# A Mamba selective-scan layer followed by a mixture-of-experts layer

A Trainium2 kernel in raw Bass, and a series of changes to it. Each change is traced through the code, then its result is given.

The Mamba part walks over pairs of sequences, with 16 scan items per pair. For each item the scalar engine writes decay factors into one of three PSUM buffers of `da`, Pool forms the input term in a ring of eight `states` slots, and the vector engine scans the two. Each scan result is multiplied by C, on Pool for the items in `ON_POOL` and on the vector engine otherwise, and the tensor engine sums the products with `fold` matmuls while it projects later pairs through `mp`. The sync engine spreads B, C, delta and delta times u over the partitions by DMA, double-buffered by pair parity. Every engine runs its own instruction stream, and counting semaphores such as `scan_done`, `hc_dve`, `hc_pool`, `sum_done` and `mp_free` order them; the expert layer afterwards works in the same way.

## The inputs

The reference program's inputs, by name, type and shape:

~~~text
L0_attn_x: float32 [32, 256, 128]
L0_attn_in_proj_w: float32 [128, 512]
L0_attn_conv_w: float32 [256, 1, 3]
L0_attn_conv_b: float32 [256]
L0_attn_x_proj_w: float32 [256, 288]
L0_attn_dt_proj_w: float32 [256, 256]
L0_attn_dt_proj_b: float32 [256]
L0_attn_out_proj_w: float32 [256, 128]
L0_attn_A_log: float32 [256, 16]
L0_attn_D_param: float32 [256]
L0_ffn_gate_w: float32 [16, 128]
L0_ffn_Wg: float32 [16, 256, 128]
L0_ffn_Wu: float32 [16, 256, 128]
L0_ffn_Wd: float32 [16, 128, 256]
L0_ffn_Ws_g: float32 [256, 128]
L0_ffn_Ws_u: float32 [256, 128]
L0_ffn_Ws_d: float32 [128, 256]
~~~

## The kernel

This version passes the check below. Parts that the changes do not touch are left out, as marked.

~~~python
from contextlib import ExitStack
import numpy as np
import concourse.bass as bass
from concourse import mybir
F32 = mybir.dt.float32
BF16 = mybir.dt.bfloat16
ALU = mybir.AluOpType
ACT = mybir.ActivationFunctionType
AX = mybir.AxisListType
P = 128
EPS = 1e-5
LOG = "natural_log"
LOG_EXP = "natural_log_exp_and_others"
def build(nc, a, out):
    B, S, DM = a["x"].shape
    TOK = B * S
    TILES = TOK // P
    DI = a["w_z"].shape[1]
    H2 = DI // P
    NG = DI // 64
    NSP = 8
    PAIRS = B // 2
    N = 2 * S
    CH = N // P
    STEPS = H2 * 4
    ITEMS = 2 * STEPS
    SPI = 2
    x_v = a["x"].rearrange("b (c p) d -> p (b c) d", p=P)
    out_v = out.rearrange("b (c p) d -> p (b c) d", p=P)
    bc_rows = nc.dram_tensor("bc_rows", (2, 32, N), F32, kind="Internal").ap()
    with ExitStack() as top:
        def sb(name, shape, dt=F32, ctx=top):
            return ctx.enter_context(nc.sbuf_tensor(name, shape, dt))
        def sem(name, ctx=top):
            return ctx.enter_context(nc.semaphore(name))
        X = sb("X", [P, TILES, DM])
# ... lines 37 to 43 left out
        O = xhT[:, :, 0:S].rearrange("p b (c d) -> p b c d", d=DM)
        x_back = [sem(f"x_back{i}") for i in range(2)]
        mamba(nc, a, X, xhT, O, ident, stats, mv, lnv, rstd, eps, x_v, bc_rows, x_back,
              dict(B=B, S=S, DM=DM, TILES=TILES, DI=DI, H2=H2, NG=NG, NSP=NSP, PAIRS=PAIRS, N=N,
                   CH=CH, STEPS=STEPS, ITEMS=ITEMS, SPI=SPI))
        experts(nc, a, X, O, xhT, ident, eps, out_v, x_back, dict(B=B, S=S, DM=DM, TILES=TILES))
def mamba(nc, a, X, xhT, O, ident, stats, mv, lnv, rstd, eps, x_v, bc_rows, x_back, k):
    B, S, DM, TILES, DI, H2, NG = (k[n] for n in ("B", "S", "DM", "TILES", "DI", "H2", "NG"))
    NSP, PAIRS, N, CH, STEPS, ITEMS, SPI = (
        k[n] for n in ("NSP", "PAIRS", "N", "CH", "STEPS", "ITEMS", "SPI"))
    RING = 8
    LAG = 4
    SP1 = S + 2
    with ExitStack() as ctx:
        def sb(name, shape, dt=F32):
            return ctx.enter_context(nc.sbuf_tensor(name, shape, dt))
        def sem(name):
            return ctx.enter_context(nc.semaphore(name))
# ... lines 62 to 68 left out
        decay = sb("decay", [P, NG * NSP])
        dskip = sb("dskip", [P, H2])
        neg_ident = sb("neg_ident", [P, P])
        zeros = sb("zeros", [P, 2 * SPI, 1])
        skip_diag = sb("skip_diag", [P, H2, P])
        fold = sb("fold", [P, 64])
        uz = sb("uz", [P, 2, 4, N])
# ... lines 76 to 84 left out
        da = ctx.enter_context(nc.psum_tensor("da", [P, 3, SPI, N], F32))
        yp = ctx.enter_context(nc.psum_tensor("yp", [P, N], F32))
        mp = ctx.enter_context(nc.psum_tensor("mp", [P, N], F32))
# ... lines 88 to 95 left out
        QT, QP = TILES // 4, PAIRS // 4
        small = [(w_u, "w_u"), (w_z[:], "w_z"), (conv_b[:], "conv_b"), (w_xdT, "w_xdT"), (w_dt, "w_dt"),
                 (w_bc[:], "w_bc"), (dt_b[:], "dt_b"), (w_out[:], "w_out"), (decay[:], "a_log"), (dskip[:], "dskip")]
        SMALL = 16 * len(small)
# ... lines 100 to 131 left out
        sp_log = sem("sp_log")
        sp_lost = sem("sp_lost")
        sp_sum = sem("sp_sum")
        zeros_set = sem("zeros_set")
        delta_ready = sem("delta_ready")
        du_ready = sem("du_ready")
        rows_out = [sem(f"rows_out{i}") for i in range(2)]
        b_in = [sem(f"b_in{i}") for i in range(2)]
        c_in = [sem(f"c_in{i}") for i in range(2)]
        dup_in = [[sem(f"dup_in{i}{h}") for h in range(H2)] for i in range(2)]
        block = ctx.enter_context(nc.Block())
        DELTA0, DELTA1, OUT, BC, Z0, Z1, CONV0, CONV1 = range(8)
        BEFORE = (CONV0, CONV1, DELTA0, DELTA1, BC, Z0, Z1)
        before = BEFORE.index
        def place(n, stage):
            if is_at(n, 0):
                return 9 + stage - (stage > OUT)
            if is_at(n, PAIRS - 1):
                return 8 * n + 6
            return 8 * n + 8 + stage
# ... lines 152 to 158 left out
        def item(i):
            return i // 8, SPI * (i % 8 // 2), i % 2
        ON_POOL = (1, 4, 7, 10, 13)
        POOL_C = len(ON_POOL)
        DVE_C = ITEMS - POOL_C
        BUFFER = (0, 1, 2, 0, 1, 2, 0, 2, 0, 2, 0, 1, 2, 0, 1, 2)
        SOFT, SOFT_FIRST, BEFORE_SOFT, AFTER_SOFT = 1, 2, 4, 11
        def on_pool(i):
            return i in ON_POOL
        def pool_c(n, i):
            return POOL_C * n + sum(j <= i for j in ON_POOL)
        def dve_c(n, i):
            return DVE_C * n + i + 1 - sum(j <= i for j in ON_POOL)
        def user_before(i):
            j = i - 1
            while BUFFER[j % ITEMS] != BUFFER[i]:
                j -= 1
            return j
        def soft(m):
            return da[:, SOFT_FIRST if is_at(m, 0) else SOFT]
        def first_columns(v):
            return v.rearrange("p h (b t) -> p (h b) t", b=2)[:, :, 0:1]
        def rows_count(m):
            return before(BC) + 1 if is_at(m, 0) else 8 * m + 4
        @block.tensor
        def _(pe):
            def project(stage, m, par, no):
# ... lines 186 to 217 left out
            def sums(m, par, step):
                h, q = step // 4, step % 4
                if q == 0:
                    if not (is_at(m, 0) and h == 0):
                        pe.wait_ge(gate_done, 2 * m + h)
                    nc.tensor.matmul(yp[:], skip_diag[:, h, :], uz[:, 1 - par, 2 + h, :], start=True, stop=False,
                                     skip_group_check=True)
                pe.wait_ge(hc_dve, dve_c(m, 2 * step + 1))
                if on_pool(2 * step) or on_pool(2 * step + 1):
                    pe.wait_ge(hc_pool, pool_c(m, 2 * step + 1))
                for s in range(SPI):
                    for i in range(2):
                        last = nc.tensor.matmul(yp[64 * i:64 * i + 64, :], fold[:], states[:, (2 * step + i) % RING, s, :],
                                                start=False, stop=(q == 3 and s == SPI - 1), skip_group_check=True)
                last.then_inc(sum_done, 1)
            def softplus(m):
                pe.wait_ge(sp_lost, m + 1)
                for h in range(H2):
                    nc.tensor.matmul(soft(m)[:, h, :], neg_ident[:], logx[:, h, :], start=False, stop=False,
                                     skip_group_check=True)
                    last = nc.tensor.matmul(soft(m)[:, h, :], neg_ident[:], relux[:, h, :], start=False, stop=True,
                                            skip_group_check=True)
                last.then_inc(sp_sum, 1)
            def turn(q):
                for n in range(QP * q, QP * q + QP):
                    pe.wait_ge(xh_ready, CH * (n + 1))
                    if n >= 4:
                        pe.wait_ge(tp_free, n - 3)
                    for c in range(CH):
                        last = nc.tensor.transpose(tp[:, n % 4, c * P:(c + 1) * P], xh[:, n % 4, c, :], ident[:])
# ... lines 248 to 252 left out
            pe.wait_ge(pads_ready, 2)
            pe.wait_ge(tp_free, 1)
            project(CONV0, 0, 0, before(CONV0))
            project(CONV1, 0, 0, before(CONV1))
# ... lines 257 to 272 left out
            for no, stage in enumerate((CONV0, CONV1)):
                project(stage, 1, 1, len(BEFORE) + no)
            pe.wait_ge(tp_free, PAIRS)
            def body(n, par, uses, first, last):
                for s in range(STEPS):
                    if s == 0 and not first:
                        sums(n - 1, 1 - par, STEPS - 1)
                    if s in (1, 2):
                        sums(n, par, s - 1)
                    no = place(n, s)
                    if s == OUT:
                        if not first:
                            output(n - 1, 1 - par, no)
                    elif s in (CONV0, CONV1):
                        if not is_at(n, PAIRS - 2, PAIRS - 1):
                            project(s, n + 2, par, no)
                    elif not last:
                        project(s, n + 1, 1 - par, no)
                    if s > 2:
                        sums(n, par, s - 1)
                    if s == 3 and not last:
                        softplus(n + 1)
            over_pairs(pe, body)
            sums(PAIRS - 1, (PAIRS - 1) % 2, STEPS - 1)
            output(PAIRS - 1, (PAIRS - 1) % 2, 8 * (PAIRS - 1) + 7)
        @block.scalar
        def _(act):
            def free(n, i):
                if on_pool(i):
                    act.wait_ge(scan_done, ITEMS * n + i + 1)
                else:
                    act.wait_ge(hc_dve, dve_c(n, i))
            def decays(n, par, uses, first, last, i):
                h, s0, g = item(i)
                factors = da[:, BUFFER[i]]
                if i in (0, 8):
                    act.wait_ge(dup_in[par][i // 8], 64 * uses + 64)
                j = user_before(i)
                if not (first and j < 0):
                    if i == AFTER_SOFT and not last:
                        act.wait_ge(du_ready, n + 2)
                    elif j >= 0:
                        free(n, j)
                    else:
                        free(n - 1, j + ITEMS)
                if (first and j < 0) or i == AFTER_SOFT or not on_pool(j % ITEMS):
                    nc.scalar.activation(first_columns(factors), zeros[:], ACT.Copy)
                src = dup[:, par, 0, h, g, :].rearrange("p (b t) -> p b t", b=2)
                for s in range(SPI):
                    col = (2 * h + g) * NSP + s0 + s
                    ins = nc.scalar.activation(factors[:, s, :].rearrange("p (b t) -> p b t", b=2)[:, :, 1:S], src[:, :, 1:S],
                                               ACT.Exp, scale=decay[:, col:col + 1])
                ins.then_inc(da_ready, 1)
            def evacuate(stage, m, par, no):
                act.wait_ge(mp_ready, no + 1)
                if stage in (CONV0, CONV1):
                    h = stage - CONV0
                    last = nc.scalar.activation(uz[:, 1 - par, 2 + h, :], mp[:], ACT.Identity, bias=conv_b[:, h:h + 1])
                elif stage in (Z0, Z1):
                    last = nc.scalar.activation(uz[:, par, stage - Z0, :], mp[:], ACT.Copy)
                elif stage in (DELTA0, DELTA1):
                    h = stage - DELTA0
                    nc.scalar.activation(absx[:, h, :], mp[:], ACT.Abs, bias=dt_b[:, h:h + 1])
                    last = nc.scalar.activation(relux[:, h, :], mp[:], ACT.Relu, bias=dt_b[:, h:h + 1])
                elif stage == OUT:
                    last = nc.scalar.activation(O[:, bass.ds(2 * m, 2)], mp[:].rearrange("p (b c d) -> p b c d", b=2, d=DM),
                                                ACT.Copy)
                last.then_inc(mp_free, 1)
            def negative_exp(m, no):
                act.wait_ge(mp_free, no + 1)
                nc.scalar.activation(absx, absx, ACT.Exp, scale=-1.0).then_inc(sp_exp, 1)
            def log(m):
                if not is_at(m, 0):
                    free(m - 1, BEFORE_SOFT)
                act.wait_ge(sp_exp, m + 1)
                nc.scalar.activation(soft(m), absx, ACT.Identity, bias=1.0).then_inc(sp_one, 1)
                act.wait_ge(sp_one, m + 1)
                nc.scalar.activation(logx[:], soft(m), ACT.Ln).then_inc(sp_log, 1)
            def softplus(m):
                act.wait_ge(sp_sum, m + 1)
                nc.scalar.activation(delta, soft(m), ACT.Copy, scale=-1.0).then_inc(delta_ready, 1)
            def parts(m, par, uses, no):
                act.wait_ge(mp_ready, no + 1)
                if not is_at(m, 0):
                    act.wait_ge(rows_out[1 - par], 16 * (uses + par))
                nc.scalar.activation(bcf[:], mp[0:32, :], ACT.Copy).then_inc(mp_free, 1)
            def inverse(part, t0, t1):
                act.wait_ge(mv_ready, t1)
                nc.scalar.activation(lnv[:, t0:t1], mv[:, t0:t1, 1], ACT.Ln, bias=eps[:, 0:1]).then_inc(ln_ready, 1)
                act.wait_ge(ln_ready, part + 1)
                nc.scalar.activation(rstd[:, t0:t1], lnv[:, t0:t1], ACT.Exp, scale=-0.5).then_inc(rstd_ready, 1)
            def turned(q):
                for n in range(QP * q, QP * q + QP):
                    act.wait_ge(tp_ready, n + 1)
                    nc.scalar.activation(xhT[:, 2 * n:2 * n + 2, 1:S + 1], tp[:, n % 4, :].rearrange("p (b t) -> p b t", b=2),
                                         ACT.Copy).then_inc(tp_free, 1)
            for tile, name in small:
                act.dma_start(tile, a[name]).then_inc(w_loaded, 16)
            act.dma_start(conv_rows, a["conv_w"].unsqueeze(0).broadcast_to([P, 3, DI])).then_inc(conv_loaded, 16)
            act.wait_ge(eps_ready, 1)
            inverse(0, 0, QT)
            act.wait_ge(decay_ready, 1)
            nc.scalar.activation(decay[:], decay[:], ACT.Exp).then_inc(exp_ready, 1)
            turned(0)
            act.wait_ge(w_loaded, SMALL)
# ... lines 378 to 381 left out
            act.wait_ge(wp_ready, 1)
            nc.scalar.activation(w_delta[:], wp[:, :, 0:DI], ACT.Copy).then_inc(wd_ready, 1)
            nc.scalar.preload_act_table_set(LOG_EXP)
            inverse(1, QT, TILES)
# ... lines 386 to 394 left out
            evacuate(Z1, 0, 0, before(Z1))
            turned(3)
            evacuate(CONV0, 1, 1, len(BEFORE))
            act.wait_ge(tp_free, PAIRS)
            act.wait_ge(decay_ready, 2)
            act.wait_ge(zeros_set, 1)
            def body(n, par, uses, first, last):
                nxt = uses + par if not isinstance(n, int) else (n + 1) // 2
                for s in range(STEPS):
# ... lines 404 to 408 left out
                    if s == 0:
# ... lines 410 to 412 left out
                        else:
                            evacuate(CONV1, n + 1, 1 - par, 8 if first else 8 * n + 7)
                            act.wait_ge(mp_free, 9 if first else 8 * n + 8)
                            nc.scalar.activation(uz[:, par, :, :], uz[:, par, :, :], ACT.Silu).then_inc(silu_done, 1)
                        nc.scalar.preload_act_table_set(LOG_EXP)
                    elif s == OUT + 1:
                        if not first:
                            evacuate(OUT, n - 1, 1 - par, no)
                    elif s == CONV0 + 1:
                        if not is_at(n, PAIRS - 2, PAIRS - 1):
                            evacuate(CONV0, n + 2, par, no)
                    elif last:
                        pass
                    elif s == BC + 1:
                        softplus(n + 1)
                        parts(n + 1, 1 - par, nxt, no)
                    else:
                        if s == DELTA0 + 1:
                            act.wait_ge(dup_in[par][1], 64 * uses + 64)
                        evacuate(s - 1, n + 1, 1 - par, no)
                        if s == DELTA1 + 1:
# ... lines 434 to 438 left out
        def _(pool):
            def times_c(n, par, uses, i):
                s0 = item(i)[1]
                if i == ON_POOL[0]:
                    pool.wait_ge(c_in[par], 32 * uses + 32)
                pool.wait_ge(scan_done, ITEMS * n + i + 1)
                nc.gpsimd.tensor_tensor(states[:, i % RING], states[:, i % RING], c_dup[:, par, s0:s0 + SPI, :], ALU.mult
                                        ).then_inc(hc_pool, 1)
            nc.gpsimd.memset(ident[:], 0.0).then_inc(id_zero, 1)
            pool.wait_ge(id_zero, 1)
            nc.gpsimd.affine_select(out=ident[:], in_=ident[:], compare_op=ALU.not_equal, fill=1.0,
                                    base=0, pattern=[[-1, P]], channel_multiplier=1).then_inc(id_ready, 1)
            nc.gpsimd.memset(xhT[:, :, 0:1], 0.0).then_inc(pads_ready, 1)
            nc.gpsimd.memset(xhT[:, :, SP1 - 1:SP1], 0.0).then_inc(pads_ready, 1)
            nc.gpsimd.memset(zeros[:], 0.0).then_inc(zeros_set, 1)
            def body(n, par, uses, first, last):
                for i in range(ITEMS):
                    h, s0, g = item(i)
                    if i in (0, 8):
                        pool.wait_ge(dup_in[par][h], 64 * uses + 64)
                    if i == 0:
                        pool.wait_ge(b_in[par], 32 * uses + 32)
                    if i % 2 == 0 and not (first and i < RING):
                        pool.wait_ge(sum_done, STEPS * n + (i - RING) // 2 + 1)
                    nc.gpsimd.tensor_tensor(states[:, i % RING], b_dup[:, par, s0:s0 + SPI, :],
                                            dup[:, par, 1, h, g, :].unsqueeze(1).broadcast_to([P, SPI, N]),
                                            ALU.mult).then_inc(dbu_ready, 1)
                    if on_pool((i - LAG) % ITEMS):
                        if i >= LAG:
                            times_c(n, par, uses, i - LAG)
                        elif not first:
                            times_c(n - 1, 1 - par, 0, i - LAG + ITEMS)
            over_pairs(pool, body)
            for i in ON_POOL:
                if i >= ITEMS - LAG:
                    times_c(PAIRS - 1, (PAIRS - 1) % 2, 0, i)
        @block.vector
        def _(dve):
            def times_c(n, par, i):
                s0 = item(i)[1]
                dve.wait_ge(scan_done, ITEMS * n + i + 1)
                nc.vector.tensor_tensor(states[:, i % RING], da[:, BUFFER[i]], c_dup[:, par, s0:s0 + SPI, :], ALU.mult
                                        ).then_inc(hc_dve, 1)
            def lost(m):
                dve.wait_ge(sp_log, m + 1)
                nc.vector.scalar_tensor_tensor(soft(m), soft(m), -1.0, absx, ALU.add, ALU.subtract).then_inc(sp_lost, 1)
            def inputs(m, par):
                dve.wait_ge(delta_ready, m + 1)
                nc.vector.scalar_tensor_tensor(dd[:, 1], soft(m), -1.0, uz[:, 1 - par, 2:4, :], ALU.mult, ALU.mult
                                               ).then_inc(du_ready, 1)
            def gate(n, par, h):
                dve.wait_ge(sum_done, STEPS * n + 4 * h + 4)
                if h == 0:
                    dve.wait_ge(silu_done, n + 2)
# ... lines 493 to 508 left out
            dve.wait_ge(x_in[0], 16)
            statistics(0, QT)
            dve.wait_ge(w_loaded, SMALL)
            nc.vector.tensor_scalar(decay[:], decay[:], 60.0, None, ALU.min).then_inc(decay_ready, 1)
            dve.wait_ge(conv_loaded, 16)
            nc.vector.tensor_tensor(w_conv[:], conv_rows, w_u.unsqueeze(1).broadcast_to([P, 3, DI]), ALU.mult
                                    ).then_inc(wc_ready, 1)
            dve.wait_ge(id_ready, 1)
            for h in range(H2):
                nc.vector.tensor_scalar(skip_diag[:, h, :], ident[:], dskip[:, h:h + 1], None, ALU.mult).then_inc(skip_ready, 1)
            nc.vector.tensor_scalar(neg_ident[:], ident[:], -1.0, None, ALU.mult).then_inc(skip_ready, 1)
            nc.vector.tensor_tensor(fold[:], ident[:, 0:64], ident[:, 64:P], ALU.add).then_inc(skip_ready, 1)
            dve.wait_ge(rstd_ready, 1)
            norm(0)
            dve.wait_ge(exp_ready, 1)
            nc.vector.tensor_scalar(decay[:], decay[:], -1.0, None, ALU.mult).then_inc(decay_ready, 1)
            for i in range(1, 4):
                dve.wait_ge(x_in[i], 16)
# ... lines 527 to 533 left out
            def body(n, par, uses, first, last):
                for i in range(ITEMS):
                    ring, factors = states[:, i % RING], da[:, BUFFER[i]]
                    dve.wait_ge(da_ready, ITEMS * n + i + 1)
                    dve.wait_ge(dbu_ready, ITEMS * n + i + 1)
                    to = ring if on_pool(i) else factors
                    nc.vector.tensor_tensor_scan(to.rearrange("p s t -> p (s t)"), factors.rearrange("p s t -> p (s t)"),
                                                 ring.rearrange("p s t -> p (s t)"),
                                                 0.0, ALU.mult, ALU.add).then_inc(scan_done, 1)
                    if i == 0 and not first:
                        times_c(n - 1, 1 - par, ITEMS - 1)
                    if i == 1:
                        dve.wait_ge(c_in[par], 32 * uses + 32)
                    if i and not on_pool(i - 1):
                        times_c(n, par, i - 1)
                    if i == 3 and not first:
                        gate(n - 1, 1 - par, 1)
                    if i == 6 and not last:
                        lost(n + 1)
                    if i == 9 and not last:
                        inputs(n + 1, 1 - par)
                    if i == 11:
                        gate(n, par, 0)
# ... lines 557 to 561 left out
        def _(sp):
            def spread(m, par, uses):
                rows = bc_rows[par].rearrange("(k s) n -> k s n", k=4)
                def broadcast(dst, first, arrived):
                    for sh in range(2):
                        sp.dma_start(dst[64 * sh:64 * sh + 64], rows[first + sh].unsqueeze(0).broadcast_to([64, NSP, N])
                                     ).then_inc(arrived, 16)
                def channels(h):
                    for g in range(2):
                        for sh in range(2):
                            sp.dma_start(dup[64 * sh:64 * sh + 64, par, :, h, g, :],
                                         dd[64 * g:64 * g + 64, :, h]).then_inc(dup_in[par][h], 16)
                if not is_at(m, 0, 1):
                    sp.wait_ge(b_in[par], 32 * uses)
                    sp.wait_ge(c_in[par], 32 * uses)
                    sp.wait_ge(dbu_ready, ITEMS * m - ITEMS)
                    sp.wait_ge(da_ready, ITEMS * m - ITEMS)
                sp.wait_ge(mp_free, rows_count(m))
                sp.dma_start(bc_rows[par], bcf[:]).then_inc(rows_out[par], 16)
                sp.wait_ge(rows_out[par], 16 * uses + 16)
                broadcast(b_dup[:, par], 2, b_in[par])
                sp.wait_ge(du_ready, m + 1)
                channels(0)
                if is_at(m, 0, 1):
                    sp.wait_ge(xh_ready, TILES // 2 * (m + 1))
                else:
                    sp.wait_ge(hc_pool, POOL_C * (m - 1))
                    sp.wait_ge(hc_dve, DVE_C * m - DVE_C)
                broadcast(c_dup[:, par], 0, c_in[par])
                channels(1)
            for i in range(4):
                if i == 1:
                    sp.wait_ge(w_loaded, SMALL)
                sp.dma_start(X[:, i * QT:(i + 1) * QT, :], x_v[:, i * QT:(i + 1) * QT, :]).then_inc(x_in[i], 16)
            spread(0, 0, 0)
            spread(1, 1, 0)
            with sp.Fori(0, (PAIRS - 2) // 2) as j:
                spread(2 * j + 2, 0, j + 1)
                spread(2 * j + 3, 1, j + 1)
            for i in range(2):
                sp.wait_ge(rows_out[i], 16 * PAIRS // 2)
                sp.wait_ge(b_in[i], 32 * PAIRS // 2)
                sp.wait_ge(c_in[i], 32 * PAIRS // 2)
            for i in range(2):
                half = slice(i * TILES // 2, (i + 1) * TILES // 2)
                sp.wait_ge(hc_dve, DVE_C * (PAIRS - 1 + i))
                sp.wait_ge(hc_pool, POOL_C * (PAIRS - 1 + i))
                sp.dma_start(X[:, half, :], x_v[:, half, :]).then_inc(x_back[i], 16)
def experts(nc, a, X, O, xhT, ident, eps, out_v, x_back, k):
    B, S, DM, TILES = (k[n] for n in ("B", "S", "DM", "TILES"))
    E, F = a["wgT"].shape[1:]
    CAP = int(S * 2.0 / E)
    FH = F // P
    PAIRS, N, CH = B // 2, 2 * S, 2 * S // P
    GB = P // E
    GROUPS = B // GB
    SLOTS = E * CAP
    EG = SLOTS // P
    Y = O
    with ExitStack() as ctx:
        def sb(name, shape, dt=F32, c=ctx):
            return c.enter_context(nc.sbuf_tensor(name, shape, dt))
        def ps(name, shape, c):
            return c.enter_context(nc.psum_tensor(name, shape, F32))
        def sems(c, *names):
            return [c.enter_context(nc.semaphore(n)) for n in names]
# ... lines 628 to 640 left out
        slot_w = sb("slot_w", [P, EG, GROUPS, GB])
        def normed(dve, dst, t):
            return nc.vector.tensor_scalar(dst, X[:, bass.ds(t, 1), :], mvf[:, bass.ds(t, 1), 0], rstdf[:, bass.ds(t, 1)],
                                           ALU.subtract, ALU.mult)
        with ExitStack() as c:
            G4 = 4
            GP, GT = PAIRS // G4, TILES // G4
# ... lines 648 to 664 left out
            L = sb("L", [P, TILES, E], c=c)
# ... lines 666 to 688 left out
            LAST = range(PAIRS - GP, PAIRS)
            @block.sync
            def _(sp):
                for tile, name in ((gate_wT, "gate_wT"), (wsgT, "wsgT"), (wsuT, "wsuT"), (wsdT, "wsdT")):
                    sp.dma_start(tile[:], a[name]).then_inc(wf_loaded, 16)
            @block.gpsimd
            def _(pool):
                nc.gpsimd.memset(mask_e[:], 0.0).then_inc(ones_set, 1)
                nc.gpsimd.memset(mask_b[:], 1.0).then_inc(ones_set, 1)
                nc.gpsimd.iota(i_t[:], pattern=[[1, S]], base=0, channel_multiplier=0).then_inc(iota_ready, 1)
                nc.gpsimd.iota(i_p[:], pattern=[[P, 2]], base=0, channel_multiplier=1).then_inc(iota_ready, 1)
                pool.wait_ge(ones_set, 2)
                nc.gpsimd.affine_select(out=mask_b[:], in_=mask_b[:], compare_op=ALU.is_ge, fill=0.0, base=0,
                                        pattern=[[-E, GB]], channel_multiplier=1).then_inc(masks_ready, 1)
                pool.wait_ge(masks_ready, 1)
                nc.gpsimd.affine_select(out=mask_b[:], in_=mask_b[:], compare_op=ALU.is_ge, fill=0.0, base=E - 1,
                                        pattern=[[E, GB]], channel_multiplier=-1).then_inc(masks_ready, 1)
                for n in range(GB):
                    if n:
                        pool.wait_ge(masks_ready, n + 2)
                    nc.gpsimd.affine_select(out=mask_e[:], in_=mask_e[:], compare_op=ALU.not_equal, fill=1.0,
                                            base=-E * n, pattern=[[-1, E]], channel_multiplier=1).then_inc(masks_ready, 1)
                for half in range(2):
                    pool.wait_ge(x_back[half], 16)
                    with pool.Fori(half * PAIRS // 2, (half + 1) * PAIRS // 2) as n:
                        pool.wait_ge(on_ready, CH * n + CH)
                        gx = X[:, bass.ds(CH * n, CH), :].rearrange("p (b c) d -> p b c d", c=2)
                        nc.gpsimd.tensor_tensor(gx, gx, O[:, bass.ds(2 * n, 2)], ALU.add).then_inc(x_ready, 1)
                for g in range(GROUPS):
                    pool.wait_ge(found, GROUPS * (CAP // 8 - 1) + g + 1)
                    nc.gpsimd.tensor_tensor(w_x[:, g].rearrange("p (e c) -> p e c", e=E), me,
                                            best[:, g].unsqueeze(1).broadcast_to([P, E, CAP]), ALU.mult).then_inc(w_expanded, 1)
            @block.scalar
            def _(act):
                def inverse(g, mvt, r, l, ready, l_ready, r_ready):
                    act.wait_ge(ready, 2 * g + 2)
                    nc.scalar.activation(lno[:, l, bass.ds(g * GT, GT)], mvt[:, bass.ds(g * GT, GT), 1], ACT.Ln,
                                         scale=1.0 / P, bias=eps[:, 0:1]).then_inc(l_ready, 1)
                    act.wait_ge(l_ready, g + 1)
                    nc.scalar.activation(r[:, bass.ds(g * GT, GT)], lno[:, l, bass.ds(g * GT, GT)], ACT.Exp,
                                         scale=-0.5).then_inc(r_ready, 1)
                def inverse_o(g):
                    inverse(g, mvo, rstdo, 0, mo_ready, lo_ready, ro_ready)
                def inverse_x(g):
                    inverse(g, mvf, rstdf, 1, mx_ready, lx_ready, rx_ready)
                def turned(n, i):
                    act.wait_ge(tp_ready, n + 1)
                    if not is_at(n, 0, 1, 2, 3):
                        act.wait_ge(up_ready, FH * (n - 3))
                    nc.scalar.activation(hT[:, i, :], tp[:], ACT.Copy).then_inc(hT_ready, 1)
                def gelus(n):
                    for h in range(FH):
# ... lines 741 to 744 left out
                def evacuate(n):
                    act.wait_ge(yp_ready, n + 1)
                    nc.scalar.activation(Y[:, bass.ds(2 * n, 2)], yp[:].rearrange("p (b c d) -> p b c d", b=2, d=DM),
                                         ACT.Copy).then_inc(yp_free, 1)
                def body(g):
                    for i in range(GP):
                        n = GP * g + i
                        gelus(n)
                        if i == 1:
                            inverse_o(g + 1)
                        if i < 3:
                            turned(n + 1, i + 1)
                            evacuate(n)
                        else:
                            inverse_x(g + 1)
                            evacuate(n)
                            turned(n + 1, 0)
# ... lines 762 to 767 left out
                gelus(LAST[0])
                act.wait_ge(soft, 2)
                nc.scalar.activation(L[:], L[:], ACT.Exp).then_inc(exp_done, 1)
                for n in LAST[1:]:
                    gelus(n)
# ... lines 773 to 776 left out
            def _(dve):
                def statistics(g, which, source, s_ready, mvt, m_ready):
# ... lines 779 to 786 left out
                    dve.wait_ge(comb_ready, 8 * g + 4 * which + 3)
                    nc.vector.tensor_scalar(mvt[:, gs, 0], s_ap, 0.5, None, ALU.mult).then_inc(m_ready, 1)
                    nc.vector.scalar_tensor_tensor(d_ap, d_ap, P / 4, d_ap, ALU.mult, ALU.mult).then_inc(comb_ready, 1)
                    dve.wait_ge(comb_ready, 8 * g + 4 * which + 4)
# ... lines 791 to 802 left out
                def norm(n, par):
                    if not is_at(n, 0, 1):
                        dve.wait_ge(tp_ready, n - 1)
                    for i in range(CH):
                        ins = normed(dve, xf[:, par, i, :], CH * n + i)
                    ins.then_inc(xf_ready, 1)
                def take_logits(n):
                    dve.wait_ge(lp_ready, n + 1)
# ... lines 811 to 819 left out
                def body(g):
                    for i in range(GP):
                        n, par = GP * g + i, i % 2
                        take_logits(n)
                        products(n)
                        if i < 2:
                            norm(n + 2, par)
                        if i == 0:
                            statistics_o(g + 1)
                        elif i == 1:
                            norm_o(g + 1)
                        elif i == 2:
                            statistics_x(g + 1)
                        else:
                            dve.wait_ge(rx_ready, g + 2)
                            norm(n + 1, 1 - par)
                            norm(n + 2, par)
# ... lines 837 to 841 left out
                dve.wait_ge(masks_ready, 2 + GB)
                nc.vector.tensor_copy(pick_b[:], mask_b[:].unsqueeze(2).broadcast_to([P, GB, P])).then_inc(copied, 1)
                statistics_x(0)
                dve.wait_ge(rx_ready, 1)
# ... lines 846 to 855 left out
                wide = [P, TILES, E]
                nc.vector.tensor_reduce(top[:], L[:], AX.X, ALU.max).then_inc(soft, 1)
                dve.wait_ge(soft, 1)
                nc.vector.tensor_tensor(L[:], L[:], top[:].unsqueeze(2).broadcast_to(wide), ALU.subtract).then_inc(soft, 1)
# ... lines 860 to 932 left out
                def body(g):
                    for k in range(GP):
                        n, par = GP * g + k, k % 2
                        logits(n, k)
                        gate_up(n, k)
                        if k < 3:
                            turn(n + 1, 1 - par)
                        down(n)
                        if k == 3:
                            turn(n + 1, 1 - par)
# ... lines 943 to 968 left out
        XG = sb("XG", [P, E, B, CAP])
        WB = 2
# ... lines 971 to 976 left out
        XO = XG[:].rearrange("p (g e) b c -> p g (e b c)", g=EG).rearrange("p g (b d) -> p g b d", d=DM)
# ... lines 978 to 987 left out
def is_at(n, *values):
    return isinstance(n, int) and n in values
def gather(nc, XG, normed, idx_x, pick_b, col_t, load_weights, k):
    E, B, CAP = XG.shape[1:]
    SLOTS, GB, DM = E * CAP, pick_b.shape[1], k["DM"]
    with ExitStack() as c:
        def sb(name, shape, dt=F32):
            return c.enter_context(nc.sbuf_tensor(name, shape, dt))
# ... lines 996 to 999 left out
        ip = c.enter_context(nc.psum_tensor("ip", [P, 2, SLOTS], F32))
        xp = c.enter_context(nc.psum_tensor("xp", [P, 2, SLOTS], F32))
        ip_ready, ib_ready, hot_ready, xt_ready, hi_ready, rest_ready, mid_ready, low_ready, xp_ready, xp_free = [
            c.enter_context(nc.semaphore(n + "_g")) for n in (
# ... lines 1004 to 1007 left out
        def _(sp):
            load_weights(sp, 0, 0)
            load_weights(sp, 1, 1)
# ... lines 1011 to 1057 left out
            def body(n, par):
                if not is_at(n, B - 2, B - 1):
                    index_copy(n + 2, par)
                    middle(n + 2, par)
                if not is_at(n, B - 4, B - 3, B - 2, B - 1):
                    high(n + 4)
                act.wait_ge(xp_ready, n + 1)
                nc.scalar.activation(XG[:, :, bass.ds(n, 1), :], xp[:, par].rearrange("p (e c) -> p e c", e=E), ACT.Copy
                                     ).then_inc(xp_free, 1)
# ... lines 1067 to 1075 left out
        def _(dve):
            def norms(n):
                for h in range(2):
                    normed(dve, xt[:, bass.ds(n, 1), h, :], 2 * n + h).then_inc(xt_ready, 1)
            def body(n, par):
                dve.wait_ge(ib_ready, n + 1)
                if not is_at(n, 0, 1):
                    dve.wait_ge(xp_ready, n - 1)
                for h in range(2):
                    mark = nc.vector.tensor_scalar(hot[:, par, h, :], ib[:, par], col_t[:, h:h + 1], None, ALU.is_equal)
                mark.then_inc(hot_ready, 1)
                if not is_at(n, B - 4, B - 3, B - 2, B - 1):
                    norms(n + 4)
            for n in range(4):
                norms(n)
            by_two(dve, B, body, 5)
# ... lines 1092 to 1100 left out
            def body(n, par):
                if not is_at(n, B - 2, B - 1):
                    low(n + 2, par)
                if not is_at(n, B - 4, B - 3, B - 2, B - 1):
                    rest(n + 4)
# ... lines 1106 to 1112 left out
def run_experts(nc, XG, XO, first_out, weights, w_in, load_weights):
    E, B, CAP = XG.shape[1:]
    wg, wu, wd = weights
    FH = wd.shape[2]
    CB = B // 2
    M = CB * CAP
    DM = wd.shape[3]
    BT = P // CAP
    EP = P // CAP
    with ExitStack() as c:
        def sb(name, shape):
            return c.enter_context(nc.sbuf_tensor(name, shape, F32))
        gl, hx = sb("glx", [P, FH, M]), sb("hx", [P, 2, FH, M])
        gp = c.enter_context(nc.psum_tensor("gpx", [P, FH, M], F32))
        up = c.enter_context(nc.psum_tensor("upx", [P, FH, M], F32))
        dp = c.enter_context(nc.psum_tensor("dpx", [P, 2, M], F32))
        gp_ready, up_ready, gl_ready, hx_ready, dp_ready, dp_free = [
            c.enter_context(nc.semaphore(n)) for n in ("gpx_ready", "upx_ready", "glx_ready", "hx_ready", "dpx_ready", "dpx_free")]
        block = c.enter_context(nc.Block())
        @block.sync
        def _(sp):
            with sp.Fori(0, E // 2 - 1) as j:
                for par in range(2):
                    n = 2 * j + 2 + par
                    sp.wait_ge(dp_ready, 2 * n - 2)
                    load_weights(sp, n, par)
# ... lines 1139 to 1202 left out
        def _(dve):
            def body(k, par):
                for h in range(FH):
                    dve.wait_ge(gl_ready, FH * k + h + 1)
                    dve.wait_ge(up_ready, FH * k + h + 1)
                    if not is_at(k, 0, 1):
                        dve.wait_ge(dp_ready, k - 1)
                    nc.vector.tensor_tensor(hx[:, par, h], gl[:, h], up[:, h], ALU.mult).then_inc(hx_ready, 1)
            by_two(dve, 2 * E, body)
            dve.wait_ge(hx_ready, FH * 2 * E)
def scatter(nc, X, Y, made, row_t, slot_i, slot_w, eps, out_v, k):
    S, DM, TILES = k["S"], k["DM"], k["TILES"]
    B, EG = k["B"], len(made)
    G4, GB = 4, B // 4
    PB = GB // 2
    AT = GB
    DE = EG // 2
    AE = EG - DE
    slot_ib, slot_wb = (v[:].rearrange("p e g b -> p e (g b)") for v in (slot_i, slot_w))
    with ExitStack() as c:
        def sb(name, shape):
            return c.enter_context(nc.sbuf_tensor(name, shape, F32))
# ... lines 1225 to 1229 left out
        yp = c.enter_context(nc.psum_tensor("yss", [P, 2, 512], F32))
        (neg_ready, dist_ready, put_act, put_dve, yp_ready, y_ready, st_ready, sq_ready, var_ready, ln_ready, r_ready,
         shift_ready, n_dve, n_act, x_dve, x_pool, stored) = [c.enter_context(nc.semaphore(f"{n}5")) for n in (
# ... lines 1233 to 1236 left out
        def _(pe):
            def body(n, par):
                pe.wait_ge(put_dve, n + 1)
                pe.wait_ge(put_act, n + 1)
                if not is_at(n, 0, 1):
                    pe.wait_ge(y_ready, n - 1)
                for h in range(2):
                    for g in range(EG):
                        mm = nc.tensor.matmul(yp[:, par, h * DM:(h + 1) * DM], put[:, par, g, h * P:(h + 1) * P],
                                              made[g][:, bass.ds(n, 1), :], start=(g == 0), stop=(g == EG - 1))
                mm.then_inc(yp_ready, 1)
            by_two(pe, B, body, 3)
# ... lines 1249 to 1286 left out
            def body(n, par):
                dve.wait_ge(yp_ready, n + 1)
                yb = Y[:, bass.ds(n, 1)]
                nc.vector.tensor_tensor(yb, yp[:, par, 0:2 * DM].rearrange("p (c d) -> p c d", c=2), yb, ALU.add
                                        ).then_inc(y_ready, 1)
                if not is_at(n, B - 1, B - 2):
                    places(n + 2, par)
                dve.wait_ge(y_ready, n + 1)
                for h in range(2):
                    nc.vector.bn_stats(st[:, bass.ds(2 * n + h, 1), :], Y[:, bass.ds(n, 1), h, :]).then_inc(st_ready, 1)
# ... lines 1297 to 1328 left out
        def _(pool):
            with pool.Fori(0, G4) as g:
                pool.wait_ge(n_dve, (2 * GB - AT) * g + 2 * PB)
                xv = X[:, bass.ds(2 * GB * g, 2 * PB), :].rearrange("p (b c) d -> p b c d", c=2)
                nc.gpsimd.tensor_tensor(xv, xv, Y[:, bass.ds(GB * g, PB)], ALU.add).then_inc(x_pool, 1)
        @block.sync
        def _(sp):
            with sp.Fori(0, G4) as g:
                sp.wait_ge(x_dve, g + 1)
                sp.wait_ge(x_pool, g + 1)
                tiles = bass.ds(2 * GB * g, 2 * GB)
                sp.dma_start(out_v[:, tiles, :], X[:, tiles, :]).then_inc(stored, 16)
            sp.wait_ge(stored, 16 * G4)
def kernel(**inputs):
# ... lines 1343 to 1347 left out
    for name, v in arrays.items():
        feeds[f"in_{name}"] = v
        aps[name] = nc.dram_tensor(f"in_{name}", v.shape, mybir.dt.from_np(v.dtype), kind="ExternalInput").ap()
    shape = inputs["L0_attn_x"].shape
    out = nc.dram_tensor("out", shape, F32, kind="ExternalOutput").ap()
# ... lines 1353 to 1355 left out
def lay_out(inputs):
    i = {n.removeprefix("L0_"): np.asarray(v) for n, v in inputs.items()}
    DI, E, F, D = i["attn_out_proj_w"].shape[0], *i["ffn_Wg"].shape
# ... lines 1359 to 1384 left out
~~~

## The check

Each version is built for the chip and then run in the instruction-level simulator with its race detector on. The run must end, and the outputs must be finite and agree with the reference within bounds. A version can fail by a data race (a PSUM bank conflict among them), a semaphore race, a deadlock, NaN or inf, wrong values, a read of memory that it has not written, or a refusal by the build. The simulator fills memory that was never written with NaN and refuses most reads of bytes that still belong to an earlier tile.

## Change 1, to the kernel above

~~~diff
--- before.py
+++ after.py
@@ -11,6 +11,7 @@
 EPS = 1e-5
 LOG = "natural_log"
 LOG_EXP = "natural_log_exp_and_others"
+FAR = 3e38
 def build(nc, a, out):
     B, S, DM = a["x"].shape
     TOK = B * S
@@ -69,7 +70,6 @@
         decay = sb("decay", [P, NG * NSP])
         dskip = sb("dskip", [P, H2])
         neg_ident = sb("neg_ident", [P, P])
-        zeros = sb("zeros", [P, 2 * SPI, 1])
         skip_diag = sb("skip_diag", [P, H2, P])
         fold = sb("fold", [P, 64])
         uz = sb("uz", [P, 2, 4, N])
@@ -132,7 +132,7 @@
         sp_log = sem("sp_log")
         sp_lost = sem("sp_lost")
         sp_sum = sem("sp_sum")
-        zeros_set = sem("zeros_set")
+        far_set = sem("far_set")
         delta_ready = sem("delta_ready")
         du_ready = sem("du_ready")
         rows_out = [sem(f"rows_out{i}") for i in range(2)]
@@ -178,6 +178,8 @@
             return da[:, SOFT_FIRST if is_at(m, 0) else SOFT]
         def first_columns(v):
             return v.rearrange("p h (b t) -> p (h b) t", b=2)[:, :, 0:1]
+        def later_columns(v):
+            return v.rearrange("p h (b t) -> p (h b) t", b=2)[:, :, 1:S]
         def rows_count(m):
             return before(BC) + 1 if is_at(m, 0) else 8 * m + 4
         @block.tensor
@@ -223,7 +225,7 @@
                     nc.tensor.matmul(yp[:], skip_diag[:, h, :], uz[:, 1 - par, 2 + h, :], start=True, stop=False,
                                      skip_group_check=True)
                 pe.wait_ge(hc_dve, dve_c(m, 2 * step + 1))
-                if on_pool(2 * step) or on_pool(2 * step + 1):
+                if on_pool(2 * step + 1):
                     pe.wait_ge(hc_pool, pool_c(m, 2 * step + 1))
                 for s in range(SPI):
                     for i in range(2):
@@ -309,19 +311,14 @@
                     act.wait_ge(dup_in[par][i // 8], 64 * uses + 64)
                 j = user_before(i)
                 if not (first and j < 0):
+                    m, j = (n, j) if j >= 0 else (n - 1, j + ITEMS)
                     if i == AFTER_SOFT and not last:
                         act.wait_ge(du_ready, n + 2)
-                    elif j >= 0:
-                        free(n, j)
                     else:
-                        free(n - 1, j + ITEMS)
-                if (first and j < 0) or i == AFTER_SOFT or not on_pool(j % ITEMS):
-                    nc.scalar.activation(first_columns(factors), zeros[:], ACT.Copy)
-                src = dup[:, par, 0, h, g, :].rearrange("p (b t) -> p b t", b=2)
+                        free(m, j)
                 for s in range(SPI):
                     col = (2 * h + g) * NSP + s0 + s
-                    ins = nc.scalar.activation(factors[:, s, :].rearrange("p (b t) -> p b t", b=2)[:, :, 1:S], src[:, :, 1:S],
-                                               ACT.Exp, scale=decay[:, col:col + 1])
+                    ins = nc.scalar.activation(factors[:, s, :], dup[:, par, 0, h, g, :], ACT.Exp, scale=decay[:, col:col + 1])
                 ins.then_inc(da_ready, 1)
             def evacuate(stage, m, par, no):
                 act.wait_ge(mp_ready, no + 1)
@@ -350,7 +347,7 @@
                 nc.scalar.activation(logx[:], soft(m), ACT.Ln).then_inc(sp_log, 1)
             def softplus(m):
                 act.wait_ge(sp_sum, m + 1)
-                nc.scalar.activation(delta, soft(m), ACT.Copy, scale=-1.0).then_inc(delta_ready, 1)
+                nc.scalar.activation(later_columns(delta), later_columns(soft(m)), ACT.Copy, scale=-1.0).then_inc(delta_ready, 1)
             def parts(m, par, uses, no):
                 act.wait_ge(mp_ready, no + 1)
                 if not is_at(m, 0):
@@ -395,9 +392,7 @@
             evacuate(Z1, 0, 0, before(Z1))
             turned(3)
             evacuate(CONV0, 1, 1, len(BEFORE))
-            act.wait_ge(tp_free, PAIRS)
             act.wait_ge(decay_ready, 2)
-            act.wait_ge(zeros_set, 1)
             def body(n, par, uses, first, last):
                 nxt = uses + par if not isinstance(n, int) else (n + 1) // 2
                 for s in range(STEPS):
@@ -450,7 +445,7 @@
                                     base=0, pattern=[[-1, P]], channel_multiplier=1).then_inc(id_ready, 1)
             nc.gpsimd.memset(xhT[:, :, 0:1], 0.0).then_inc(pads_ready, 1)
             nc.gpsimd.memset(xhT[:, :, SP1 - 1:SP1], 0.0).then_inc(pads_ready, 1)
-            nc.gpsimd.memset(zeros[:], 0.0).then_inc(zeros_set, 1)
+            nc.gpsimd.memset(first_columns(delta), FAR).then_inc(far_set, 1)
             def body(n, par, uses, first, last):
                 for i in range(ITEMS):
                     h, s0, g = item(i)
@@ -483,7 +478,7 @@
                 dve.wait_ge(sp_log, m + 1)
                 nc.vector.scalar_tensor_tensor(soft(m), soft(m), -1.0, absx, ALU.add, ALU.subtract).then_inc(sp_lost, 1)
             def inputs(m, par):
-                dve.wait_ge(delta_ready, m + 1)
+                dve.wait_ge(sp_sum, m + 1)
                 nc.vector.scalar_tensor_tensor(dd[:, 1], soft(m), -1.0, uz[:, 1 - par, 2:4, :], ALU.mult, ALU.mult
                                                ).then_inc(du_ready, 1)
             def gate(n, par, h):
@@ -509,7 +504,7 @@
             dve.wait_ge(x_in[0], 16)
             statistics(0, QT)
             dve.wait_ge(w_loaded, SMALL)
-            nc.vector.tensor_scalar(decay[:], decay[:], 60.0, None, ALU.min).then_inc(decay_ready, 1)
+            nc.vector.tensor_scalar(decay[:], decay[:], 60.0, -80.0, ALU.min, ALU.max).then_inc(decay_ready, 1)
             dve.wait_ge(conv_loaded, 16)
             nc.vector.tensor_tensor(w_conv[:], conv_rows, w_u.unsqueeze(1).broadcast_to([P, 3, DI]), ALU.mult
                                     ).then_inc(wc_ready, 1)
@@ -580,6 +575,7 @@
                 sp.dma_start(bc_rows[par], bcf[:]).then_inc(rows_out[par], 16)
                 sp.wait_ge(rows_out[par], 16 * uses + 16)
                 broadcast(b_dup[:, par], 2, b_in[par])
+                sp.wait_ge(delta_ready, m + 1)
                 sp.wait_ge(du_ready, m + 1)
                 channels(0)
                 if is_at(m, 0, 1):
@@ -593,6 +589,7 @@
                 if i == 1:
                     sp.wait_ge(w_loaded, SMALL)
                 sp.dma_start(X[:, i * QT:(i + 1) * QT, :], x_v[:, i * QT:(i + 1) * QT, :]).then_inc(x_in[i], 16)
+            sp.wait_ge(far_set, 1)
             spread(0, 0, 0)
             spread(1, 1, 0)
             with sp.Fori(0, (PAIRS - 2) // 2) as j:
~~~

The change replaces the zeroed first columns of `da` by `FAR` in `delta`, clamps `decay`, starts `inputs` on `sp_sum`, and narrows the `hc_pool` wait in `sums`. Two things are to be checked: whether every Pool product in `states` is ordered before `sums` reads it, and whether `inputs` and `softplus` may both access `soft(m)` after `sp_sum` without conflict.

Steps 2 and 5 of `sums` consume items 4 and 10, both in `ON_POOL`, yet `on_pool(2 * step + 1)` is false there. Only `hc_dve` is awaited, and the vector engine's `times_c` waits for `scan_done`, never for `hc_pool`. Pool's products of items 4 and 10 are unordered against the `fold` matmuls. That is a fault, but a later one.

For pair 0, `soft(0)` is `da[:, SOFT_FIRST]`. The scalar engine's `softplus` waits for `sp_sum` at 1 and reads its later columns. `inputs` on the vector engine now waits for the same count and reads all of it. `delta_ready` used to hold the vector engine back; now `sp` waits for it instead. In the printed lines the scalar engine waits for `du_ready` only at `AFTER_SOFT`. Nothing orders the two reads, and the Trainium skill's PSUM page counts read against read on one bank and quadrant as a collision.

This comes first: `channels(0)` waits for `delta_ready` and `du_ready`, and item 0's factors wait for `dup_in`. The factors, which the deleted `tp_free` wait preceded, and step 2 follow.

Verdict: it fails with a data race.

Result: the version failed with a data race.

~~~text
PsumBankConflict: PSUM bank conflict (core 0): Activation READ(da) and the earlier DVE READ(da) both use PSUM bank 4, partitions 0-31, and nothing orders them: the earlier instruction is DVE instruction #170 and engine Activation is only synchronized with DVE instructions through #169. Two engines may not access one 2048-byte PSUM bank within the same 32-partition quadrant at the same time, reads included and whether or not their bytes overlap (here partitions 0-127 on DVE and 0-127 on Activation): the bank is one single-ported RAM per partition and the hardware does not arbitrate. On trn2 the NEFF runs to completion and NRT reports TRAINIUM_NC_ERROR_TYPE_PSUM_COLLISION (NRT_EXEC_COMPLETED_WITH_ERR, code 1004), a colliding read can return corrupted data and a colliding Activation or DVE write is mostly dropped; measured for every pairing of a PE write, an Activation read or write and a DVE read or write in one block, clean across quadrants and across banks. Order the two with a semaphore wait, or put them on different banks. (neuron-cc's scheduler fences such pairs, in a pass concourse does not run; Tile serializes the accesses to each PSUM bank.)
[cut]
~~~

## Change 2, to the kernel above

~~~diff
--- before.py
+++ after.py
@@ -52,7 +52,7 @@
     NSP, PAIRS, N, CH, STEPS, ITEMS, SPI = (
         k[n] for n in ("NSP", "PAIRS", "N", "CH", "STEPS", "ITEMS", "SPI"))
     RING = 8
-    LAG = 4
+    LAG = 2
     SP1 = S + 2
     with ExitStack() as ctx:
         def sb(name, shape, dt=F32):
@@ -137,10 +137,10 @@
         du_ready = sem("du_ready")
         rows_out = [sem(f"rows_out{i}") for i in range(2)]
         b_in = [sem(f"b_in{i}") for i in range(2)]
-        c_in = [sem(f"c_in{i}") for i in range(2)]
+        c_in = [[sem(f"c_in{i}{half}") for half in range(2)] for i in range(2)]
         dup_in = [[sem(f"dup_in{i}{h}") for h in range(H2)] for i in range(2)]
         block = ctx.enter_context(nc.Block())
-        DELTA0, DELTA1, OUT, BC, Z0, Z1, CONV0, CONV1 = range(8)
+        DELTA0, DELTA1, BC, OUT, Z0, Z1, CONV0, CONV1 = range(8)
         BEFORE = (CONV0, CONV1, DELTA0, DELTA1, BC, Z0, Z1)
         before = BEFORE.index
         def place(n, stage):
@@ -179,7 +179,7 @@
         def first_columns(v):
             return v.rearrange("p h (b t) -> p (h b) t", b=2)[:, :, 0:1]
         def rows_count(m):
-            return before(BC) + 1 if is_at(m, 0) else 8 * m + 4
+            return before(BC) + 1 if is_at(m, 0) else place(0, BC) + 1 if is_at(m, 1) else 8 * m + BC + 1
         @block.tensor
         def _(pe):
             def project(stage, m, par, no):
@@ -418,13 +418,14 @@
                     elif s == OUT + 1:
                         if not first:
                             evacuate(OUT, n - 1, 1 - par, no)
+                        if not last:
+                            softplus(n + 1)
                     elif s == CONV0 + 1:
                         if not is_at(n, PAIRS - 2, PAIRS - 1):
                             evacuate(CONV0, n + 2, par, no)
                     elif last:
                         pass
                     elif s == BC + 1:
-                        softplus(n + 1)
                         parts(n + 1, 1 - par, nxt, no)
                     else:
                         if s == DELTA0 + 1:
@@ -439,8 +440,8 @@
         def _(pool):
             def times_c(n, par, uses, i):
                 s0 = item(i)[1]
-                if i == ON_POOL[0]:
-                    pool.wait_ge(c_in[par], 32 * uses + 32)
+                if i in (1, 4):
+                    pool.wait_ge(c_in[par][i // 4], 32 * uses + 32)
                 pool.wait_ge(scan_done, ITEMS * n + i + 1)
                 nc.gpsimd.tensor_tensor(states[:, i % RING], states[:, i % RING], c_dup[:, par, s0:s0 + SPI, :], ALU.mult
                                         ).then_inc(hc_pool, 1)
@@ -542,8 +543,8 @@
                                                  0.0, ALU.mult, ALU.add).then_inc(scan_done, 1)
                     if i == 0 and not first:
                         times_c(n - 1, 1 - par, ITEMS - 1)
-                    if i == 1:
-                        dve.wait_ge(c_in[par], 32 * uses + 32)
+                    if i in (1, 6):
+                        dve.wait_ge(c_in[par][i // 6], 32 * uses + 32)
                     if i and not on_pool(i - 1):
                         times_c(n, par, i - 1)
                     if i == 3 and not first:
@@ -562,9 +563,11 @@
         def _(sp):
             def spread(m, par, uses):
                 rows = bc_rows[par].rearrange("(k s) n -> k s n", k=4)
-                def broadcast(dst, first, arrived):
+                def broadcast(dst, first, states, arrived):
+                    count = states.stop - states.start
                     for sh in range(2):
-                        sp.dma_start(dst[64 * sh:64 * sh + 64], rows[first + sh].unsqueeze(0).broadcast_to([64, NSP, N])
+                        sp.dma_start(dst[64 * sh:64 * sh + 64, states],
+                                     rows[first + sh, states].unsqueeze(0).broadcast_to([64, count, N])
                                      ).then_inc(arrived, 16)
                 def channels(h):
                     for g in range(2):
@@ -572,14 +575,12 @@
                             sp.dma_start(dup[64 * sh:64 * sh + 64, par, :, h, g, :],
                                          dd[64 * g:64 * g + 64, :, h]).then_inc(dup_in[par][h], 16)
                 if not is_at(m, 0, 1):
-                    sp.wait_ge(b_in[par], 32 * uses)
-                    sp.wait_ge(c_in[par], 32 * uses)
                     sp.wait_ge(dbu_ready, ITEMS * m - ITEMS)
                     sp.wait_ge(da_ready, ITEMS * m - ITEMS)
                 sp.wait_ge(mp_free, rows_count(m))
                 sp.dma_start(bc_rows[par], bcf[:]).then_inc(rows_out[par], 16)
                 sp.wait_ge(rows_out[par], 16 * uses + 16)
-                broadcast(b_dup[:, par], 2, b_in[par])
+                broadcast(b_dup[:, par], 2, slice(0, NSP), b_in[par])
                 sp.wait_ge(du_ready, m + 1)
                 channels(0)
                 if is_at(m, 0, 1):
@@ -587,7 +588,8 @@
                 else:
                     sp.wait_ge(hc_pool, POOL_C * (m - 1))
                     sp.wait_ge(hc_dve, DVE_C * m - DVE_C)
-                broadcast(c_dup[:, par], 0, c_in[par])
+                for half in range(2):
+                    broadcast(c_dup[:, par], 0, slice(half * NSP // 2, (half + 1) * NSP // 2), c_in[par][half])
                 channels(1)
             for i in range(4):
                 if i == 1:
@@ -601,7 +603,8 @@
             for i in range(2):
                 sp.wait_ge(rows_out[i], 16 * PAIRS // 2)
                 sp.wait_ge(b_in[i], 32 * PAIRS // 2)
-                sp.wait_ge(c_in[i], 32 * PAIRS // 2)
+                for half in range(2):
+                    sp.wait_ge(c_in[i][half], 32 * PAIRS // 2)
             for i in range(2):
                 half = slice(i * TILES // 2, (i + 1) * TILES // 2)
                 sp.wait_ge(hc_dve, DVE_C * (PAIRS - 1 + i))
@@ -721,6 +724,7 @@
             @block.scalar
             def _(act):
                 def inverse(g, mvt, r, l, ready, l_ready, r_ready):
+                    nc.scalar.preload_act_table_set(LOG_EXP)
                     act.wait_ge(ready, 2 * g + 2)
                     nc.scalar.activation(lno[:, l, bass.ds(g * GT, GT)], mvt[:, bass.ds(g * GT, GT), 1], ACT.Ln,
                                          scale=1.0 / P, bias=eps[:, 0:1]).then_inc(l_ready, 1)
~~~

The change sets `LAG` to 2, splits `c_in` by state halves, swaps stages `BC` and `OUT`, moves `softplus`, removes two waits from `spread`, and preloads a table in `inverse`. Two things are to be checked: whether each reader of `c_dup` has waited for the half it reads, and whether the remaining waits in `spread` order earlier broadcasts before `bc_rows[par]` and `b_dup` are rewritten.

`item` gives items 0 to 3 and 8 to 11 states 0 to 3, and the other items states 4 to 7. With `LAG = 2` Pool multiplies items 1, 4, 7, 10 and 13 at i = 3, 6, 9, 12 and 15 of the same body, waiting for `c_in[par][0]` before item 1 and `c_in[par][1]` before item 4. The vector engine waits for half 0 at i = 1, before the product of item 0, and for half 1 at i = 6, before that of item 5. Two DMAs of 16 per use match `32 * uses + 32`. Every reader has waited.

For m of 2 or more, `dbu_ready` at 16(m - 1) covers pair m - 2's reads of `b_dup`, which Pool began after `b_in[par]` reached 32 * uses. `da_ready` at 16(m - 1) includes item 15 of that pair, whose factors waited through `free` for the vector product of item 12, the previous user of buffer 2. That product follows both `c_in` waits. All earlier broadcasts have therefore landed before `bc_rows[par]` is rewritten. `rows_count` follows the swap, with 12 and then 8m + 3, and `softplus` still runs at step 4.

Verdict: it passes the check.

Result: the version passed the check.

## Change 3, to the kernel above

~~~diff
--- before.py
+++ after.py
@@ -11,6 +11,7 @@
 EPS = 1e-5
 LOG = "natural_log"
 LOG_EXP = "natural_log_exp_and_others"
+FAR = 3e38
 def build(nc, a, out):
     B, S, DM = a["x"].shape
     TOK = B * S
@@ -69,7 +70,6 @@
         decay = sb("decay", [P, NG * NSP])
         dskip = sb("dskip", [P, H2])
         neg_ident = sb("neg_ident", [P, P])
-        zeros = sb("zeros", [P, 2 * SPI, 1])
         skip_diag = sb("skip_diag", [P, H2, P])
         fold = sb("fold", [P, 64])
         uz = sb("uz", [P, 2, 4, N])
@@ -132,7 +132,7 @@
         sp_log = sem("sp_log")
         sp_lost = sem("sp_lost")
         sp_sum = sem("sp_sum")
-        zeros_set = sem("zeros_set")
+        far_set = sem("far_set")
         delta_ready = sem("delta_ready")
         du_ready = sem("du_ready")
         rows_out = [sem(f"rows_out{i}") for i in range(2)]
@@ -178,6 +178,8 @@
             return da[:, SOFT_FIRST if is_at(m, 0) else SOFT]
         def first_columns(v):
             return v.rearrange("p h (b t) -> p (h b) t", b=2)[:, :, 0:1]
+        def later_columns(v):
+            return v.rearrange("p h (b t) -> p (h b) t", b=2)[:, :, 1:S]
         def rows_count(m):
             return before(BC) + 1 if is_at(m, 0) else 8 * m + 4
         @block.tensor
@@ -223,7 +225,7 @@
                     nc.tensor.matmul(yp[:], skip_diag[:, h, :], uz[:, 1 - par, 2 + h, :], start=True, stop=False,
                                      skip_group_check=True)
                 pe.wait_ge(hc_dve, dve_c(m, 2 * step + 1))
-                if on_pool(2 * step) or on_pool(2 * step + 1):
+                if on_pool(2 * step + 1):
                     pe.wait_ge(hc_pool, pool_c(m, 2 * step + 1))
                 for s in range(SPI):
                     for i in range(2):
@@ -309,19 +311,14 @@
                     act.wait_ge(dup_in[par][i // 8], 64 * uses + 64)
                 j = user_before(i)
                 if not (first and j < 0):
+                    m, j = (n, j) if j >= 0 else (n - 1, j + ITEMS)
                     if i == AFTER_SOFT and not last:
                         act.wait_ge(du_ready, n + 2)
-                    elif j >= 0:
-                        free(n, j)
                     else:
-                        free(n - 1, j + ITEMS)
-                if (first and j < 0) or i == AFTER_SOFT or not on_pool(j % ITEMS):
-                    nc.scalar.activation(first_columns(factors), zeros[:], ACT.Copy)
-                src = dup[:, par, 0, h, g, :].rearrange("p (b t) -> p b t", b=2)
+                        free(m, j)
                 for s in range(SPI):
                     col = (2 * h + g) * NSP + s0 + s
-                    ins = nc.scalar.activation(factors[:, s, :].rearrange("p (b t) -> p b t", b=2)[:, :, 1:S], src[:, :, 1:S],
-                                               ACT.Exp, scale=decay[:, col:col + 1])
+                    ins = nc.scalar.activation(factors[:, s, :], dup[:, par, 0, h, g, :], ACT.Exp, scale=decay[:, col:col + 1])
                 ins.then_inc(da_ready, 1)
             def evacuate(stage, m, par, no):
                 act.wait_ge(mp_ready, no + 1)
@@ -350,7 +347,7 @@
                 nc.scalar.activation(logx[:], soft(m), ACT.Ln).then_inc(sp_log, 1)
             def softplus(m):
                 act.wait_ge(sp_sum, m + 1)
-                nc.scalar.activation(delta, soft(m), ACT.Copy, scale=-1.0).then_inc(delta_ready, 1)
+                nc.scalar.activation(later_columns(delta), later_columns(soft(m)), ACT.Copy, scale=-1.0).then_inc(delta_ready, 1)
             def parts(m, par, uses, no):
                 act.wait_ge(mp_ready, no + 1)
                 if not is_at(m, 0):
@@ -395,9 +392,7 @@
             evacuate(Z1, 0, 0, before(Z1))
             turned(3)
             evacuate(CONV0, 1, 1, len(BEFORE))
-            act.wait_ge(tp_free, PAIRS)
             act.wait_ge(decay_ready, 2)
-            act.wait_ge(zeros_set, 1)
             def body(n, par, uses, first, last):
                 nxt = uses + par if not isinstance(n, int) else (n + 1) // 2
                 for s in range(STEPS):
@@ -450,7 +445,7 @@
                                     base=0, pattern=[[-1, P]], channel_multiplier=1).then_inc(id_ready, 1)
             nc.gpsimd.memset(xhT[:, :, 0:1], 0.0).then_inc(pads_ready, 1)
             nc.gpsimd.memset(xhT[:, :, SP1 - 1:SP1], 0.0).then_inc(pads_ready, 1)
-            nc.gpsimd.memset(zeros[:], 0.0).then_inc(zeros_set, 1)
+            nc.gpsimd.memset(first_columns(delta), FAR).then_inc(far_set, 1)
             def body(n, par, uses, first, last):
                 for i in range(ITEMS):
                     h, s0, g = item(i)
@@ -509,7 +504,7 @@
             dve.wait_ge(x_in[0], 16)
             statistics(0, QT)
             dve.wait_ge(w_loaded, SMALL)
-            nc.vector.tensor_scalar(decay[:], decay[:], 60.0, None, ALU.min).then_inc(decay_ready, 1)
+            nc.vector.tensor_scalar(decay[:], decay[:], 60.0, -80.0, ALU.min, ALU.max).then_inc(decay_ready, 1)
             dve.wait_ge(conv_loaded, 16)
             nc.vector.tensor_tensor(w_conv[:], conv_rows, w_u.unsqueeze(1).broadcast_to([P, 3, DI]), ALU.mult
                                     ).then_inc(wc_ready, 1)
@@ -593,6 +588,7 @@
                 if i == 1:
                     sp.wait_ge(w_loaded, SMALL)
                 sp.dma_start(X[:, i * QT:(i + 1) * QT, :], x_v[:, i * QT:(i + 1) * QT, :]).then_inc(x_in[i], 16)
+            sp.wait_ge(far_set, 1)
             spread(0, 0, 0)
             spread(1, 1, 0)
             with sp.Fori(0, (PAIRS - 2) // 2) as j:
~~~

The change replaces the zeroed first columns of `da` by `FAR` kept in `delta`, bounds `decay` below, exponentiates whole rows, and narrows the `hc_pool` wait in `sums`. Two things are to be checked: whether the first columns of `delta` hold `FAR` for every pair and yield zero factors, and whether every Pool product in `states` is ordered before `sums` reads it.

Pool stores `FAR` once, `sp` waits for `far_set`, and `softplus` writes only `later_columns(delta)`. The clamp keeps the decay magnitude between e^-80 and e^60, so its product with -3e38 is about -5400 or lower, down to minus infinity, and on the chip `Exp` gives zero. At steps 2 and 5 `sums` awaits only `hc_dve`, so Pool's products of items 4 and 10 are unordered: a fault, but step 2 needs scans, which need factors first.

The diff also deletes `act.wait_ge(tp_free, PAIRS)`. `gx` views CH tiles as two by two, so N is 512. `da`, `yp` and `mp` then fill all eight banks, and the four one-bank slots of `tp`, a transpose target, must overlap `da`. `turn` waits for `tp_free` only up to PAIRS - 4. In the first body items 0, 1 and 2 write all three buffers without `free`, after `decay_ready` and `dup_in`. No semaphore separates the last `turned` reads from the `Exp` writes of items 0 and 1.

The detector calls that a race. On the chip, in-order ACTIVATEs overlap by about 93 ns (the Trainium skill's ScalarE page) and `evacuate(CONV0, 1, 1, len(BEFORE))` lies between, so this pair should not overlap there.

Verdict: it fails with a data race.

Result: the version failed with a data race.

~~~text
RaceCondition: Single-core race (core 0)
WRITE(da) without proper synchronization with prior op READ(da) which is Activation instruction #44, but this WRITE is only synchronized with Activation instructions through #43.
Prior Instruction I-912 : ACT Activation wait:S[tp_ready]>=13 out=[dt.float32@xhT_set+6193:[[8256, 128], [258, 2], [1, 256]]] in=[dt.float32@da_set:[[3072, 128], [1, 512]], 0, 1, 0] func=ActivationFunctionType.Copy  update:S[tp_free]++1
Current Instruction I-923 : ACT Activation wait:S[dup_in00]>=64 out=[dt.float32@da_set:[[3072, 128], [1, 512]]] in=[dt.float32@dup_set:[[8192, 128], [1, 512]], 0, dt.float32@decay_set:[[32, 128], [1, 1]], 0] func=ActivationFunctionType.Exp 
~~~

## Change 4, on top of change 2

~~~diff
--- before.py
+++ after.py
@@ -52,7 +52,7 @@
     NSP, PAIRS, N, CH, STEPS, ITEMS, SPI = (
         k[n] for n in ("NSP", "PAIRS", "N", "CH", "STEPS", "ITEMS", "SPI"))
     RING = 8
-    LAG = 2
+    LAG = 4
     SP1 = S + 2
     with ExitStack() as ctx:
         def sb(name, shape, dt=F32):
@@ -275,10 +275,8 @@
             pe.wait_ge(tp_free, PAIRS)
             def body(n, par, uses, first, last):
                 for s in range(STEPS):
-                    if s == 0 and not first:
-                        sums(n - 1, 1 - par, STEPS - 1)
-                    if s in (1, 2):
-                        sums(n, par, s - 1)
+                    if s == 3 and not last:
+                        softplus(n + 1)
                     no = place(n, s)
                     if s == OUT:
                         if not first:
@@ -288,10 +286,10 @@
                             project(s, n + 2, par, no)
                     elif not last:
                         project(s, n + 1, 1 - par, no)
-                    if s > 2:
+                    if s:
                         sums(n, par, s - 1)
-                    if s == 3 and not last:
-                        softplus(n + 1)
+                    elif not first:
+                        sums(n - 1, 1 - par, STEPS - 1)
             over_pairs(pe, body)
             sums(PAIRS - 1, (PAIRS - 1) % 2, STEPS - 1)
             output(PAIRS - 1, (PAIRS - 1) % 2, 8 * (PAIRS - 1) + 7)
@@ -543,8 +541,8 @@
                                                  0.0, ALU.mult, ALU.add).then_inc(scan_done, 1)
                     if i == 0 and not first:
                         times_c(n - 1, 1 - par, ITEMS - 1)
-                    if i in (1, 6):
-                        dve.wait_ge(c_in[par][i // 6], 32 * uses + 32)
+                    if i in (1, 5):
+                        dve.wait_ge(c_in[par][i // 5], 32 * uses + 32)
                     if i and not on_pool(i - 1):
                         times_c(n, par, i - 1)
                     if i == 3 and not first:
~~~

The change returns `LAG` to 4, issues `softplus(n + 1)` and each projection before `sums` in the tensor engine's body, and moves one `c_in` wait on the vector engine to item 5. Two things are to be checked: whether `sp_lost` and `mp_free` can advance without the `sums` now queued behind their waits, and whether `times_c` on Pool covers every `ON_POOL` item across pair boundaries.

`softplus(n + 1)` waits for `sp_lost` at n + 2, given by `lost` at vector item 6. Up to there `gate(n - 1, 1 - par, 1)` and Pool's item 6 ask for `sum_done` 8n, which is `sums(n - 1, 7)`, queued at step 0; `sums(n, 2)` is not needed. At steps 0 to 2 the projections need the previous stage evacuated. Factors up to item 5 wait for nothing past the vector product of item 2, which precedes the gate at i = 3. Pool's items 0 to 3 ask for at most 8n - 2, reached by `sums(n - 1, 5)` in the body before. Both semaphores advance.

With `LAG = 4` Pool issues items 1, 4, 7 and 10 at i = 5, 8, 11 and 14. Item 13 falls at i = 1 of the next body, since (1 - 4) % 16 is 13; the last pair's follows the loop, as 13 >= 12. Its `uses` of 0 goes unread, because `c_in` is awaited only for items 1 and 4. `spread(n + 1)` waits for `hc_pool` 5n before overwriting that `c_dup`. The vector wait at i = 5 still precedes item 5's product at i = 6.

Verdict: it passes the check.

Result: the version passed the check.
